# A change to a kernel

A Trainium2 kernel in raw Bass. Each change is traced through the code before it is run; then its result is given, and at the end why.

## The inputs

From the reference program:

~~~python
kernel_name = 'mk_conv_attn_hybrid_d2_conv_nchw512_r2_86bd14'
~~~

The reference program's inputs, by name, type and shape:

~~~text
x: float32 [4, 256, 32, 32]
L0_conv_norm_gamma: float32 [256]
L0_conv_norm_beta: float32 [256]
L0_conv_wq: float32 [256, 256]
L0_conv_bq: float32 [256]
L0_conv_wk: float32 [256, 256]
L0_conv_bk: float32 [256]
L0_conv_wv: float32 [256, 256]
L0_conv_bv: float32 [256]
L0_conv_wp: float32 [256, 256]
L0_conv_bp: float32 [256]
L1_attn_q_w: float32 [256, 256]
L1_attn_k_w: float32 [256, 256]
L1_attn_v_w: float32 [256, 256]
L1_attn_o_w: float32 [256, 256]
L1_attn_gate_w: float32 [512, 256]
L1_attn_up_w: float32 [512, 256]
L1_attn_down_w: float32 [256, 512]
L1_attn_norm1_w: float32 [256]
L1_attn_norm2_w: float32 [256]
L1_ffn_gate_w: float32 [8, 256]
L1_ffn_w1: float32 [8, 1024, 256]
L1_ffn_b1: float32 [8, 1024]
L1_ffn_w2: float32 [8, 256, 1024]
L1_ffn_b2: float32 [8, 256]
~~~

## The kernel

This version passes the check below. Parts that the changes do not touch are left out, as marked.

~~~python
from contextlib import ExitStack
import concourse.bass as bass
from concourse import mybir
F32 = mybir.dt.float32
F32R = mybir.dt.float32r
F16 = mybir.dt.float16
U32 = mybir.dt.uint32
ALU = mybir.AluOpType
ACT = mybir.ActivationFunctionType
AX = mybir.AxisListType
P = 128
B = 4
C = 256
T = 1024
CC = C // P
GROUP = 8
QB = T // P
# ... lines 18 to 21 left out
class Scope:
# ... lines 23 to 25 left out
    def sb(self, name, shape, dt=F32):
        return self.ctx.enter_context(self.nc.sbuf_tensor(f"{self.tag}_{name}", shape, dt))
    def ps(self, name, shape, dt=F32):
        return self.ctx.enter_context(self.nc.psum_tensor(f"{self.tag}_{name}", shape, dt))
    def sem(self, name):
        sem = self.ctx.enter_context(self.nc.semaphore(f"{self.tag}_{name}"))
# ... lines 32 to 39 left out
def make_constants(nc, ident, ident_h, group_mean):
    with ExitStack() as ctx:
        s = Scope(nc, ctx, "const")
        filled, selected = s.sem("filled"), s.sem("selected")
        with nc.Block() as block:
            @block.gpsimd
            def _(pool):
# ... lines 47 to 59 left out
                pool.tensor_copy(ident_h[:, :], ident[:, :]).then_inc(selected, 1)
                pool.wait_ge(selected, 4)
        s.clear()
def prepare_weights(nc, tag, units, ident, further=()):
    with ExitStack() as ctx:
# ... lines 65 to 67 left out
        turned = [s.ps(f"turned{i}", [P, 512]) for i in range(3)]
        loaded = [s.sem(f"loaded{i}") for i in range(3)]
        turned_full, unit_read, hi_done, lo_done = (s.sem(n) for n in ("turned_full", "unit_read", "hi_done", "lo_done"))
# ... lines 71 to 74 left out
        with nc.Block() as block:
            @block.sync
            def _(sp):
                for u, (w, _, _) in enumerate(units):
                    if u >= 3:
                        sp.wait_ge(unit_read, u - 2)
                    sp.dma_start(view(u), w.rearrange("(o p) i -> p o i", p=P)).then_inc(loaded[u % 3], 16)
                for dst, src, sem in further:
                    sp.dma_start(dst, src, allow_slow_non_contiguous=dst.shape[-1] < P).then_inc(sem, 16)
            @block.tensor
            def _(pe):
                for n, (u, k) in enumerate(strips):
# ... lines 87 to 89 left out
                    if n >= 3:
                        pe.wait_ge(lo_done, n - 2)
                    for o in range(w.shape[0] // P):
                        last = pe.transpose(turned[n % 3][:, o * P:(o + 1) * P], view(u)[:, o, k * P:(k + 1) * P], ident[:, :])
                    last.then_inc(turned_full, 1)
                    if k == w.shape[1] // P - 1:
                        pe.wait_ge(turned_full, n + 1)
                        pe.sem_inc(unit_read, 1)
            @block.scalar
            def _(act):
                for n, (u, k) in enumerate(strips):
                    w, hi, _ = units[u]
                    act.wait_ge(turned_full, n + 1)
                    act.activation(hi[:, k, :], turned[n % 3][:, 0:w.shape[0]], ACT.Copy).then_inc(hi_done, 1)
            @block.vector
            def _(dve):
                for n, (u, k) in enumerate(strips):
                    w, hi, lo = units[u]
                    dve.wait_ge(hi_done, n + 1)
                    dve.tensor_tensor(lo[:, k, :], turned[n % 3][:, 0:w.shape[0]], hi[:, k, :].bitcast(F32),
                                      ALU.subtract).then_inc(lo_done, 1)
                dve.wait_ge(lo_done, len(strips))
# ... lines 112 to 187 left out
def conv_attention(nc, xs, x1, scale, shift, norm, fills, ident, w, bias, bias_loaded):
# ... lines 189 to 191 left out
    with ExitStack() as ctx:
# ... lines 193 to 204 left out
        turned = s.ps("turned", [P, QB, P])
# ... lines 206 to 223 left out
        with nc.Block() as block:
            @block.sync
            def _(sp):
                for dst, src, sem in fills:
                    sp.dma_start(dst, src).then_inc(sem, 16)
                with sp.Fori(0, B) as b:
                    sp.wait_ge(unit_done, (b + 1) * UNITS)
                    sp.dma_start(x1[b].rearrange("(c p) t -> p c t", p=P), xs[:, b, :, :]).then_inc(stored, 16)
                sp.wait_ge(stored, 16 * B)
                for _, _, sem in fills:
                    sp.wait_ge(sem, 16)
            @block.tensor
            def _(pe):
# ... lines 237 to 267 left out
                def turn(b, i):
                    pe.wait_ge(probs_ready, b * QB + i + 1)
                    pe.wait_ge(pt_lo_done, b * QB + i)
                    for j in range(QB):
                        last = pe.transpose(turned[:, j, :], probs[i % 2][:, j * P:(j + 1) * P], ident[:, :])
                    last.then_inc(turned_full, 1)
# ... lines 274 to 310 left out
                pe.wait_ge(bias_loaded, 64)
# ... lines 312 to 321 left out
            def _(act):
# ... lines 323 to 328 left out
                def exps(b, i):
                    act.wait_ge(neg_done, b * QB + i + 1)
                    act.wait_ge(turned_full, b * QB + max(i - 1, 0))
                    act.activation(probs[i % 2][:, :], score[i % 2][:, :], ACT.Exp, bias=negmax[:, i:i + 1], scale=SCALE,
                                   accum_out=rowsum[:, i:i + 1]).then_inc(exp_done, 1)
                def pt(b, i):
                    act.wait_ge(turned_full, b * QB + i + 1)
                    act.wait_ge(av_done, b * NG)
                    act.activation(pt_hi[:, i // GQ, :, i % GQ * P:(i % GQ + 1) * P], turned[:, :, :], ACT.Copy).then_inc(pt_hi_done, 1)
# ... lines 338 to 363 left out
                act.wait_ge(bias_loaded, 64)
# ... lines 365 to 370 left out
            def _(dve):
# ... lines 372 to 391 left out
                def pt(b, i):
                    dve.wait_ge(pt_hi_done, b * QB + i + 1)
                    qs = slice(i % GQ * P, (i % GQ + 1) * P)
                    dve.tensor_tensor(pt_lo[:, i // GQ, :, qs], turned[:, :, :], pt_hi[:, i // GQ, :, qs].bitcast(F32), ALU.subtract).then_inc(pt_lo_done, 1)
# ... lines 396 to 439 left out
                dve.wait_ge(bias_loaded, 64)
# ... lines 441 to 447 left out
D = C
# ... lines 449 to 457 left out
def token_block(nc, x1, t2, ident, ident_h, weights, norm1_w, norm2_w):
# ... lines 459 to 467 left out
    with ExitStack() as ctx:
# ... lines 469 to 471 left out
        xin = [s.sb(f"xin{i}", [P, CC, 2 * P]) for i in range(2)]
# ... lines 473 to 483 left out
        n1, n2 = s.sb("n1", [P, D]), s.sb("n2", [P, D])
# ... lines 485 to 495 left out
        junk, junk_qk = s.sb("junk", [P, D]), s.sb("junk_qk", [P, D])
        squares = [probs[:, i, 2:4, :] for i in range(2)]
        bank = s.ps("bank", [P, 8, 512])
# ... lines 499 to 506 left out
        names = tuple(f"w{n}_loaded" for n in range(len(weights))) + (
                 "w_full", "w_hi", "w_lo", "half_inv", "half_attn", "half_hi", "half_lo", "consts", "xin0", "xin1", "norm_loaded", "x_full", "x_copied", "stats_done", "front_scal", "front_act", "late_scal", "late_act", "res_done", "u_done", "h_done",
                 "hsq_done", "h_full", "hT_hi", "hT_lo", "qkv_full", "qk_copied", "v_copied", "gsq_done", "fac_done",
# ... lines 510 to 512 left out
                 "ff_hi_done", "ff_lo_done", "down_full", "o_added", "t2_done", "t2_stored", "log_done", "alpha_done", "passed")
        S = {n: s.sem(n) for n in names}
# ... lines 515 to 517 left out
        def split_of(n):
            unit, k = strips[n]
            if unit < 3:
                return *(part[:, k, unit * D:(unit + 1) * D] for part in w["qkv"]), D
            return *(part[:, k, :] for part in w[("gate", "up", "down", "o")[unit - 3]]), weights[unit].shape[0]
# ... lines 523 to 528 left out
        with nc.Block() as block:
            @block.gpsimd
            def _(pool):
                pool.memset(ones[:, :], 1.0).then_inc(S["consts"], 1)
                pool.memset(mask[:, :], 1.0).then_inc(S["consts"], 1)
                for slot in range(2):
                    pool.memset(stack[:, slot, :, :, :, 3, :], 0.0).then_inc(S["consts"], 1)
                pool.wait_ge(S["consts"], 4)
                pool.affine_select(out=mask[:, :], in_=mask[:, :], compare_op=ALU.is_ge, fill=0.0, base=0,
                                   pattern=[[1, P]], channel_multiplier=-1).then_inc(S["consts"], 1)
                for slot in range(2):
                    pool.memset(stack[:, slot, 0, :, :, 3, 2:4], 1.0).then_inc(S["consts"], 1)
                    pool.memset(stack[:, slot, 1, :, :, 3, 0:2], 1.0).then_inc(S["consts"], 1)
                def second_high(b):
                    for pr in range(PAIRS):
                        pool.wait_ge(S["stack_hi"], b * 3 * PAIRS + (3 * pr + 1))
                        pool.sem_inc(S["passed"], 1)
# ... lines 546 to 548 left out
                with pool.Fori(1, B) as b:
                    second_high(b)
            CONSTS = 9
            @block.sync
            def _(sp):
                def load(b, pr):
                    if not isinstance(b, int) or b or pr > 1:
                        sp.wait_ge(S["x_full"], b * PAIRS + (pr - 1))
                    sp.dma_start(xin[pr % 2][:, :, :], x1[b].rearrange("(c p) (n q) -> n p c q", p=P, q=2 * P)[pr]).then_inc(S[f"xin{pr % 2}"], 16)
                def store(b):
                    for pr in range(PAIRS):
                        sp.wait_ge(S["t2_done"], b * PAIRS + (pr + 1))
                        sp.dma_start(t2.rearrange("(b n t p) d -> b n p t d", p=P, t=2, n=PAIRS)[b, pr],
                                     res[:, 2 * pr:2 * pr + 2, :]).then_inc(S["t2_stored"], 16)
                def load_weight(n):
                    sp.dma_start(staged[n], weights[n].rearrange("(o p) i -> p o i", p=P)).then_inc(S[f"w{n}_loaded"], 16)
# ... lines 565 to 570 left out
                for dst, src in ((n1, norm1_w), (n2, norm2_w)):
                    sp.dma_start(dst[:, :], src.rearrange("(a d) -> a d", a=1).to_broadcast((P, D))).then_inc(S["norm_loaded"], 16)
                for n in range(3, len(weights)):
                    load_weight(n)
                with sp.Fori(1, B) as b:
# ... lines 576 to 579 left out
                sp.wait_ge(S["t2_stored"], 16 * PAIRS * B)
            @block.tensor
            def _(pe):
                def x_turned(b, pr):
                    pe.wait_ge(S[f"xin{pr % 2}"], 16 * (b * (PAIRS // 2) + (pr // 2 + 1)))
# ... lines 585 to 588 left out
                    for t in range(2):
                        for c in range(CC):
                            last = pe.transpose(bank[:, 4 + pr % 2, (t * CC + c) * P:(t * CC + c + 1) * P],
                                                xin[pr % 2][:, c, t * P:(t + 1) * P], ident[:, :])
                    last.then_inc(S["x_full"], 1)
                def h_turned(b, pr):
# ... lines 595 to 603 left out
                    last.then_inc(S["h_full"], 1)
# ... lines 605 to 616 left out
                def stacks(b, pr):
                    for n in range(4 * pr, 4 * pr + 4):
# ... lines 619 to 630 left out
                        out = bank[:, stack_bank(n), :].bitcast(F16)
                        for hh in range(H):
                            last = pe.transpose(out[:, hh * P:(hh + 1) * P],
                                                stack[:, pr % 2, side, t % 2, hh, :, :], ident_h[:, :])
# ... lines 635 to 686 left out
                def output(b, pr, nb=None):
# ... lines 688 to 695 left out
                    for t in range(2):
                        toks = slice((2 * pr + t) * P, (2 * pr + t + 1) * P)
                        last = split_product(pe, bank[:, o_bank(pr), t * D:(t + 1) * D],
# ... lines 699 to 707 left out
                def gate(b, n):
# ... lines 709 to 712 left out
                    for i in range(2):
                        wh, wl = w[("gate", "up")[i]]
# ... lines 715 to 718 left out
                def down(b, pr, nb=None):
                    wh, wl = w["down"]
                    g = pr // 2
                    pe.wait_ge(S["ff_lo_done"], b * 2 * FC + (g + 1) * FC)
                    if g == 1:
                        pe.wait_ge(S["t2_done"], b * PAIRS + (pr - 1))
                        if nb is not None:
                            pe.wait_ge(S[("qT_done", "kT_done")[pr % 2]], nb * NT + 4)
                    else:
                        pe.wait_ge(S["h2T_lo"], (b + 1) * PAIRS)
                    for t in range(2):
                        own = slice((2 * pr + t) % 4 * P, ((2 * pr + t) % 4 + 1) * P)
                        last = split_product(pe, bank[:, 4 + pr % 2, t * D:(t + 1) * D],
                                             [(ff_hi[:, f, own], ff_lo[:, f, own], wh[:, f, :], wl[:, f, :]) for f in range(FC)])
                    last.then_inc(S["down_full"], 1)
# ... lines 734 to 760 left out
                def late(b, nb):
# ... lines 762 to 781 left out
                    down(b, 0)
                    qkv(nb, 6)
                    qkv(nb, 7)
                    down(b, 1)
# ... lines 786 to 791 left out
                    down(b, 2, nb)
                    stacks(nb, 2)
                    down(b, 3, nb)
                    stacks(nb, 3)
                def last_late(b):
# ... lines 797 to 807 left out
                    down(b, 0)
                    down(b, 1)
                    for n in range(5, 8):
                        gate(b, n)
                    down(b, 2)
                    down(b, 3)
                pe.wait_ge(S["consts"], CONSTS)
# ... lines 815 to 817 left out
                with pe.Fori(1, B - 1) as b:
# ... lines 819 to 823 left out
            def _(act):
# ... lines 825 to 839 left out
                def h_high(b, pr):
                    act.wait_ge(S["h_full"], b * PAIRS + (pr + 1))
# ... lines 842 to 916 left out
                def q_turned(b, pr):
                    for t in (2 * pr, 2 * pr + 1):
                        act.wait_ge(S["stack_full"], b * 2 * NT + 2 * t + 1)
                        act.activation(qkT[:, 0, :, t * P:(t + 1) * P],
                                       bank[:, stack_bank(2 * t), :].bitcast(F16).rearrange("p (h q) -> p h q", h=H), ACT.Copy).then_inc(S["qT_done"], 1)
# ... lines 922 to 931 left out
                def weight_high(n):
                    hi, _, rows = split_of(n)
                    act.wait_ge(S["w_full"], n + 1)
                    act.activation(hi, bank[:, n % 4, 0:rows], ACT.Copy).then_inc(S["w_hi"], 1)
# ... lines 936 to 1029 left out
                act.wait_ge(S["consts"], CONSTS)
# ... lines 1031 to 1033 left out
                with act.Fori(1, B - 1) as b:
# ... lines 1035 to 1039 left out
            def _(dve):
# ... lines 1041 to 1045 left out
                def statistics(b):
# ... lines 1047 to 1052 left out
                    dve.sem_inc(S["passed"], 1)
# ... lines 1054 to 1081 left out
                def v_copy(b, t):
                    dve.wait_ge(S["qkv_full"], b * 2 * NT + (2 * t + 2))
                    dve.tensor_copy(v[:, t, :], bank[:, 7, 0:D]).then_inc(S["v_copied"], 1)
# ... lines 1085 to 1135 left out
                def scale_qk(b, pr):
                    ts = slice(2 * pr, 2 * pr + 2)
                    dve.tensor_tensor(qk[:, ts, :, :].rearrange("p t s d -> p (t s) d"), qk[:, ts, :, :].rearrange("p t s d -> p (t s) d"),
                                      fac[:, ts, :].rearrange("p t s -> p (t s)").rearrange("p (n a) -> p n a", a=1).to_broadcast((P, 4, D)), ALU.mult).then_inc(S["scaled"], 1)
# ... lines 1140 to 1216 left out
                def mean_square(b, half):
                    dve.wait_ge(S["x2sq_done"], b * NT + (half + 1) * NT // 2)
                    ts = slice(half * NT // 2, (half + 1) * NT // 2)
                    dve.tensor_scalar(mean_sq[:, ts], hsq2[:, ts], 1.0 / D, F32_EPS, ALU.mult, ALU.add).then_inc(LS, 1)
# ... lines 1221 to 1246 left out
                def k_turned(b, n):
# ... lines 1248 to 1250 left out
                    dve.tensor_copy(qkT[:, 1, :, n // 2 * P:(n // 2 + 1) * P],
                                    bank[:, stack_bank(n), :].bitcast(F16).rearrange("p (h q) -> p h q", h=H)).then_inc(S["kT_done"], 1)
# ... lines 1253 to 1266 left out
                def weight_low(n):
                    hi, lo, rows = split_of(n)
                    dve.wait_ge(S["w_hi"], n + 1)
                    dve.tensor_tensor(lo, bank[:, n % 4, 0:rows], hi.bitcast(F32), ALU.subtract).then_inc(S["w_lo"], 1)
# ... lines 1271 to 1388 left out
                dve.wait_ge(S["consts"], CONSTS)
# ... lines 1390 to 1392 left out
                with dve.Fori(1, B - 1) as b:
                    attention(b, b + 1)
                    late(b, b + 1)
                attention(B - 1, None)
                last_late(B - 1)
                dve.wait_ge(S["t2_done"], B * PAIRS)
E_N = 8
HID = 1024
HC = HID // P
TILES = B * T // P
TOPK = 2
# ... lines 1404 to 1410 stand in the diff
AHEAD = 1
def route(nc, t2, rows, ident, gate_w, w1, w2, w1T, w2T, expert_of):
    PER = TILES // TURNS
    CH = 4
    BANKS = 8
    each = AHEAD * BANKS // TURNS
    own = {i * PER // each: [divmod(a * each + i, BANKS) for a in range(TURNS)] for i in range(each)}
    with ExitStack() as ctx:
        s = Scope(nc, ctx, "route")
        xrow = s.sb("xrow", [P, TILES, ROW], F16)
        tok = [s.sb(f"tok{i}", [P, PER, D]) for i in range(2)]
        natural = s.sb("natural", [P, CH, 4 * D])
        gT = s.sb("gT", [P, CC, E_N])
        xT = s.sb("xT", [P, 2, CC, P])
        stats, mv = s.sb("stats", [P, PER, 6]), s.sb("mv", [P, PER, 2])
        va, vb = s.sb("va", [P, PER]), s.sb("vb", [P, PER])
        top, idx = s.sb("top", [P, PER, 8]), s.sb("idx", [P, PER, 8], U32)
        logit = s.sb("logit", [P, PER, E_N])
        idxf = s.sb("idxf", [P, TILES, TOPK])
        oh = s.sb("oh", [P, TOPK, TILES, E_N])
        member = s.sb("member", [P, TILES, E_N])
        before = s.sb("before", [P, P])
        all_ones = s.sb("all_ones", [P, P])
        iota_e = s.sb("iota_e", [P, E_N])
        iota_t = s.sb("iota_t", [P, TILES // GT])
        iota_s = s.sb("iota_s", [1, GROUPS])
        within, total = s.sb("within", [P, TILES, E_N]), s.sb("total", [P, TILES, E_N])
        scan = s.sb("scan", [P, 2, TILES, E_N])
        cmp = s.sb("cmp", [P, E_N, TILES // GT])
        groups_e = s.sb("groups_e", [P, E_N])
# ... lines 1441 to 1447 stand in the diff
        pbank = s.ps("pbank", [P, 2, TILES * E_N])
        names = ("consts", "gate_loaded", "tok0", "tok1", "chunk0", "chunk1", "chunk2", "chunk3", "w_full", "w_hi", "w_lo",
                 "stats_done", "var_done", "root_done", "rstd_done", "x_done", "x_hi", "x_lo", "xT_full", "xT_copied",
                 "logit_full", "logit_copied", "top_done", "idx_done", "plan", "counted", "exp_done", "choice_kept", "weights_set",
                 "pos_done", "scattered0", "scattered1", "map_done")
        S = {n: s.sem(n) for n in names}
        w1_v = w1.rearrange("e (a o p) d -> e a p o d", a=2, p=P)
        w2_v = w2.rearrange("e (a p) h -> e a p h", p=P)
        t2_v = t2.rearrange("(a t p) d -> a p t d", p=P, t=PER)
        def wdest(e, n):
            c, half = n // 2, n % 2
            if c < 2:
                return tuple(w1T[:, e, part, half, c * 512:(c + 1) * 512] for part in range(2))
            return tuple(w2T[:, e, part, half * 4:(half + 1) * 4, (c - 2) * P:(c - 1) * P] for part in range(2))
# ... lines 1462 to 1464 left out
        with nc.Block() as block:
            @block.gpsimd
            def _(pool):
                def load(a):
                    pool.dma_start(tok[a % 2][:, :, :], t2_v[a]).then_inc(S[f"tok{a % 2}"], 16)
                load(0)
                load(1)
                pool.memset(before[:, :], 1.0).then_inc(S["consts"], 1)
                pool.memset(all_ones[:, :], 1.0).then_inc(S["consts"], 1)
                pool.iota(iota_e[:, :], pattern=[[1, E_N]], base=0, channel_multiplier=0, allow_small_or_imprecise_dtypes=True).then_inc(S["consts"], 1)
                pool.iota(iota_t[:, :], pattern=[[GS, TILES // GT]], base=0, channel_multiplier=0, allow_small_or_imprecise_dtypes=True).then_inc(S["consts"], 1)
                pool.iota(iota_s[:, :], pattern=[[1, GROUPS]], base=0, channel_multiplier=0, allow_small_or_imprecise_dtypes=True).then_inc(S["consts"], 1)
                pool.iota(xrow[:, :, 2 * D:2 * D + 2].bitcast(U32).rearrange("p t a -> p (t a)"), pattern=[[P, TILES]], base=0, channel_multiplier=1).then_inc(S["consts"], 1)
                pool.wait_ge(S["consts"], 6)
                pool.affine_select(out=before[:, :], in_=before[:, :], compare_op=ALU.is_gt, fill=0.0, base=0,
                                   pattern=[[1, P]], channel_multiplier=-1).then_inc(S["consts"], 1)
                for a in range(2, TURNS):
                    pool.wait_ge(S["x_lo"], a - 1)
                    pool.wait_ge(S["xT_full"], (a - 1) * PER)
                    load(a)
                for k in range(TOPK):
                    pool.wait_ge(S["pos_done"], k + 1)
                    pool.wait_ge(S["weights_set"], 1)
                    for half in range(2):
                        ts = range(half * TILES // 2, (half + 1) * TILES // 2)
                        if k:
                            pool.wait_ge(S[f"scattered{half}"], k * len(ts) * 16)
                            own = slice(ts.start, ts.stop)
                            pool.tensor_copy(xrow[:, own, 2 * D + 2:2 * D + 4].bitcast(F32)[:, :, 0], wt[:, k, own]).then_inc(S["weights_set"], 1)
                            pool.wait_ge(S["weights_set"], 2 + half)
                        for t in ts:
                            pool.indirect_dma_start(rows, bass.IndirectOffsetOnAxis(ap=pos[:, k, t:t + 1], axis=0),
                                                    xrow[:, t, :].bitcast(U32), None).then_inc(S[f"scattered{half}"], 16)
                for half in range(2):
                    pool.wait_ge(S[f"scattered{half}"], TOPK * TILES // 2 * 16)
            CONSTS = 7
            @block.sync
            def _(sp):
                def chunk(e, c):
                    src = w1_v[e, c] if c < 2 else w2_v[e, c - 2]
                    dst = natural[:, c, :].rearrange("p (o d) -> p o d", d=D) if c < 2 else natural[:, c, :]
                    sp.dma_start(dst, src).then_inc(S[f"chunk{c}"], 16)
                for k in range(CC):
                    sp.dma_start(gT[:, k, :], gate_w[:, k * P:(k + 1) * P].rearrange("e p -> p e"), allow_slow_non_contiguous=True).then_inc(S["gate_loaded"], 16)
                for c in range(CH):
                    chunk(0, c)
                with sp.Fori(0, E_N - 1) as e:
                    for c in range(CH):
                        sp.wait_ge(S["w_full"], e * BANKS + (2 * c + 2))
                        chunk(e + 1, c)
            @block.scalar
            def _(act):
# ... lines 1517 to 1523 left out
                for a in range(TURNS):
                    for i in range(PER):
# ... lines 1526 to 1528 left out
                        act.activation(xT[:, i % 2, :, :], xbank[i % 2][:, 0:CC * P].rearrange("p (c q) -> p c q", c=CC), ACT.Copy).then_inc(S["xT_copied"], 1)
                        if i == 0:
                            act.wait_ge(S["x_done"], (a + 1) * PER)
                            act.activation(xrow[:, a * PER:(a + 1) * PER, 0:D], tok[a % 2][:, :, :], ACT.Copy, scale=GAIN).then_inc(S["x_hi"], 1)
# ... lines 1533 to 1538 left out
                with act.Fori(AHEAD, E_N) as e:
# ... lines 1540 to 1542 left out
            def _(pe):
                def weight(e, n):
# ... lines 1545 to 1549 left out
                    for i in range(4):
                        src = natural[:, c, i * D + half * P:i * D + (half + 1) * P] if c < 2 else natural[:, c, (half * 4 + i) * P:(half * 4 + i + 1) * P]
                        last = pe.transpose(wbank[n % 4][:, i * P:(i + 1) * P], src, ident[:, :])
                    last.then_inc(S["w_full"], 1)
                def logits(a, i):
# ... lines 1555 to 1557 left out
                    for k in range(CC):
                        last = pe.matmul(lbank[:, i, :], xT[:, i % 2, k, :], gT[:, k, :], start=k == 0, stop=k == CC - 1)
                    last.then_inc(S["logit_full"], 1)
                pe.wait_ge(S["gate_loaded"], 16 * CC)
                for a in range(TURNS):
                    for i in range(PER):
# ... lines 1564 to 1566 left out
                        for k in range(CC):
                            last = pe.transpose(xbank[i % 2][:, k * P:(k + 1) * P], tok[a % 2][:, i, k * P:(k + 1) * P], ident[:, :])
# ... lines 1569 to 1574 left out
                pe.wait_ge(S["consts"], CONSTS)
# ... lines 1576 to 1579 left out
                with pe.Fori(AHEAD, E_N) as e:
# ... lines 1581 to 1583 left out
            def _(dve):
# ... lines 1585 to 1588 left out
                def variance(a):
                    dve.wait_ge(S[f"tok{a % 2}"], 16 * (a // 2 + 1))
                    for i in range(PER):
                        dve.bn_stats(stats[:, i, :], tok[a % 2][:, i, :]).then_inc(S["stats_done"], 1)
# ... lines 1593 to 1597 left out
                def normalise(a):
# ... lines 1599 to 1601 left out
                    for i in range(PER):
                        dve.tensor_scalar(tok[a % 2][:, i, :], tok[a % 2][:, i, :], mv[:, i, 0:1], va[:, i:i + 1], ALU.subtract, ALU.mult).then_inc(S["x_done"], 1)
                def low_parts(a):
                    dve.wait_ge(S["x_hi"], a + 1)
                    rs = slice(a * PER, (a + 1) * PER)
                    dve.scalar_tensor_tensor(xrow[:, rs, D:2 * D], tok[a % 2][:, :, :], GAIN, xrow[:, rs, 0:D], ALU.mult, ALU.subtract).then_inc(S["x_lo"], 1)
# ... lines 1608 to 1635 left out
                dve.wait_ge(S["consts"], CONSTS)
                for k in range(TOPK):
                    dve.tensor_tensor(oh[:, k, :, :], idxf[:, :, k:k + 1].to_broadcast((P, TILES, E_N)),
                                      iota_e[:, :].rearrange("p (a e) -> p a e", a=1).to_broadcast((P, TILES, E_N)), ALU.is_equal).then_inc(S["map_done"], 1)
# ... lines 1640 to 1647 left out
                wfield = xrow[:, :, 2 * D + 2:2 * D + 4].bitcast(F32)
                dve.tensor_copy(wfield[:, :, 0], wt[:, 0, :]).then_inc(S["weights_set"], 1)
                dve.wait_ge(S["counted"], 2)
                dve.tensor_copy(within[:, :, :], pbank[:, 0, :].rearrange("p (t e) -> p t e", e=E_N)).then_inc(plan, 1)
                dve.tensor_copy(total[:, :, :], pbank[:, 1, :].rearrange("p (t e) -> p t e", e=E_N)).then_inc(plan, 1)
                dve.wait_ge(plan, 8)
                dve.tensor_copy(scan[:, 0, :, :], total[:, :, :]).then_inc(plan, 1)
                n, step, at = 9, 1, 0
                while step < TILES:
                    dve.wait_ge(plan, n)
                    dve.tensor_copy(scan[:, 1 - at, 0:step, :], scan[:, at, 0:step, :]).then_inc(plan, 1)
                    dve.tensor_tensor(scan[:, 1 - at, step:TILES, :], scan[:, at, step:TILES, :], scan[:, at, 0:TILES - step, :], ALU.add).then_inc(plan, 1)
                    n, step, at = n + 2, step * 2, 1 - at
                dve.wait_ge(plan, n)
                dve.tensor_tensor(cmp[:, :, :], scan[:, at, TILES - 1, :].rearrange("p (e a) -> p e a", a=1).to_broadcast((P, E_N, TILES // GT)),
                                  iota_t[:, :].rearrange("p (a t) -> p a t", a=1).to_broadcast((P, E_N, TILES // GT)), ALU.is_gt).then_inc(plan, 1)
# ... lines 1664 to 1672 left out
                n, step, ea = n + 1, 1, 0
                while step < E_N:
                    dve.wait_ge(plan, n)
                    dve.tensor_copy(esc[:, 1 - ea, 0:step], esc[:, ea, 0:step]).then_inc(plan, 1)
                    dve.tensor_tensor(esc[:, 1 - ea, step:E_N], esc[:, ea, step:E_N], esc[:, ea, 0:E_N - step], ALU.add).then_inc(plan, 1)
                    n, step, ea = n + 2, step * 2, 1 - ea
                dve.wait_ge(plan, n)
                ends = esc[0:1, ea, 0:E_N - 1]
                dve.tensor_tensor(cmp_s[:, :, :], iota_s[:, :].rearrange("p (s a) -> p s a", a=1).to_broadcast((1, GROUPS, E_N - 1)),
                                  ends.rearrange("p (a e) -> p a e", a=1).to_broadcast((1, GROUPS, E_N - 1)), ALU.is_ge).then_inc(plan, 1)
# ... lines 1683 to 1685 left out
                dve.tensor_reduce(sum_s[:, :], cmp_s[:, :, :], AX.X, ALU.add).then_inc(plan, 1)
                dve.scalar_tensor_tensor(within[:, :, :], esc[:, 1 - ea, :].rearrange("p (a e) -> p a e", a=1).to_broadcast((P, TILES, E_N)), float(GS),
# ... lines 1688 to 1690 left out
                dve.tensor_copy(expert_of[:, :], sum_s[:, :]).then_inc(plan, 1)
                n += 1
                for k in range(TOPK):
                    dve.tensor_tensor(oh[:, k, :, :], oh[:, k, :, :], within[:, :, :], ALU.mult).then_inc(plan, 1)
                    n += 1
                    dve.wait_ge(plan, n)
                    dve.tensor_reduce(posf[:, :], oh[:, k, :, :], AX.X, ALU.add).then_inc(plan, 1)
                    n += 1
                    dve.wait_ge(plan, n)
                    dve.tensor_copy(pos[:, k, :], posf[:, :]).then_inc(S["pos_done"], 1)
                    dve.wait_ge(S["pos_done"], k + 1)
# ... lines 1702 to 1726 stand in the diff
            with eng.Fori(0, (GROUPS - 3) // 4) as i:
                for r in range(4):
                    step(i * 4 + (3 + r), (3 + r) % 4)
        assert (GROUPS - 3) % 4 == 0
        def early(j, n):
            return isinstance(j, int) and j < n
        with nc.Block() as block:
            @block.sync
            def _(sp):
                sp.dma_start(b1T[:, :, :], b1.rearrange("e (c p) -> p e c", p=P), allow_slow_non_contiguous=True).then_inc(S["bias_loaded"], 16)
# ... lines 1737 to 1745 stand in the diff
                def step(j, r):
                    pool.wait_ge(S["y_done"], j + 1)
                    if not early(j, 1):
                        pool.wait_ge(S["added"], j * (16 * GT))
                    pool.sem_inc(S["passed"], 1)
                    for t in range(GT):
                        pool.indirect_dma_start(acc, bass.IndirectOffsetOnAxis(ap=meta[r][:, t, 0:1].bitcast(U32), axis=0),
                                                y[r % 2][:, t, :], None, compute_op=ALU.add).then_inc(S["added"], 16)
                all_tiles(pool, step)
                pool.wait_ge(S["added"], GROUPS * 16 * GT)
            @block.tensor
# ... lines 1757 to 1783 stand in the diff
                            last.then_inc(S["h_full"], 1)
                def down(j, r):
                    q, e = r % 2, expert(j)
                    pe.wait_ge(S["lo_done"], j + 1)
                    if not early(j, 2):
                        pe.wait_ge(S["ysum_done"], j - 1)
                    for t in range(GT):
                        n = 0
                        for c in range(HC):
                            for hp, wp in ((0, 0), (0, 1), (1, 0)):
                                last = pe.matmul(ybank[q][:, t, :], (hid_hi, hid_lo)[hp][q][:, c, t * P:(t + 1) * P], w2T[:, e, wp, c, :],
                                                 start=n == 0, stop=n == 3 * HC - 1)
# ... lines 1796 to 1815 stand in the diff
                act.wait_ge(S["bias_loaded"], 32)
                def step(j, r):
                    q = r % 2
                    e = act.value_load(expert_of[0:1, bass.ds(j, 1)], min_val=0, max_val=E_N - 1)
                    if not early(j, 2):
                        act.wait_ge(S["lo_done"], j - 1)
                    for c in range(HC):
                        act.wait_ge(S["h_full"], j * (HC // 2) + (c // 2 + 1))
                        act.activation(hid[q][:, c, :], hbank[:, c, :], ACT.Gelu, bias=b1T[:, e, c:c + 1],
                                       scale=1.0 / (GAIN * GAIN)).then_inc(S["gelu_done"], 1)
                all_tiles(act, step)
# ... lines 1827 to 1839 stand in the diff
                    dve.tensor_scalar(hid_hi[q][:, :, :], hid[q][:, :, :], HID_GAIN, None, ALU.mult).then_inc(S["hi_done"], 1)
                    dve.wait_ge(S["hi_done"], j + 1)
                    dve.scalar_tensor_tensor(hid_lo[q][:, :, :], hid[q][:, :, :], HID_GAIN, hid_hi[q][:, :, :], ALU.mult, ALU.subtract).then_inc(S["lo_done"], 1)
                def out(j, r):
                    q = r % 2
                    e = dve.value_load(expert_of[0:1, bass.ds(j, 1)], min_val=0, max_val=E_N - 1)
                    dve.wait_ge(S["y_full"], j + 1)
                    dve.scalar_tensor_tensor(ysum[q][:, :, :], ybank[q][:, :, :], 1.0 / (GAIN * HID_GAIN),
                                             b2r[:, bass.ds(e, 1), :].to_broadcast((P, GT, D)), ALU.mult, ALU.add).then_inc(S["ysum_done"], 1)
# ... lines 1849 to 1872 stand in the diff
def write_out(nc, acc, out, ident):
    PER = T // P
    with ExitStack() as ctx:
        s = Scope(nc, ctx, "out")
        tok = [s.sb(f"tok{i}", [P, PER, D]) for i in range(B)]
        res = [s.sb(f"res{i}", [P, CC, T]) for i in range(2)]
        bank = [s.ps(f"bank{i}", [P, 512]) for i in range(4)]
        loaded = [s.sem(f"loaded{i}") for i in range(2 * B)]
        stored = [s.sem(f"stored{i}") for i in range(2)]
        full, copied, copied_act = (s.sem(n) for n in ("full", "copied", "copied_act"))
        src = acc[0:B * T, :].rearrange("(b t p) d -> b p t d", p=P, t=PER)
        UN = 2 * CC
        with nc.Block() as block:
            @block.sync
            def _(sp):
                for b in range(B):
                    for h in range(2):
                        ts = slice(h * PER // 2, (h + 1) * PER // 2)
                        sp.dma_start(tok[b][:, ts, :], src[b][:, ts, :]).then_inc(loaded[2 * b + h], 16)
            @block.tensor
            def _(pe):
                for b in range(B):
                    for n in range(UN):
# ... lines 1896 to 1899 left out
                        for i in range(4):
                            last = pe.transpose(bank[n][:, i * P:(i + 1) * P], tok[b][:, h * 4 + i, c * P:(c + 1) * P], ident[:, :])
# ... lines 1902 to 1925 left out
def make_blank_rows(nc, blank):
    with ExitStack() as ctx:
        s = Scope(nc, ctx, "fill")
        zeroed, numbered = s.sem("zeroed"), s.sem("numbered")
        with nc.Block() as block:
            @block.gpsimd
            def _(pool):
                pool.memset(blank[:, :, :], 0.0).then_inc(zeroed, 1)
                pool.wait_ge(zeroed, 1)
                pool.iota(blank[:, :, 2 * D:2 * D + 2].bitcast(U32), pattern=[[P, GT], [0, 1]], base=B * T, channel_multiplier=1).then_inc(numbered, 1)
                pool.wait_ge(numbered, 1)
        s.clear()
def build(nc, x, p, out):
    x1 = nc.dram_tensor("x1_scratch", (B, C, T), F32).ap()
    acc = nc.dram_tensor("acc_scratch", (B * T + GT * P, D), F32).ap()
    rows = nc.dram_tensor("rows_scratch", (GROUPS * GS, ROW // 2), U32).ap()
    with ExitStack() as whole:
        s = Scope(nc, whole, "all")
        ident, ident_h = s.sb("ident", [P, P]), s.sb("ident_h", [P, P], F16)
        with ExitStack() as ctx:
            s = Scope(nc, ctx, "l0")
            group_mean = s.sb("group_mean", [P, P])
            make_constants(nc, ident, ident_h, group_mean)
            blank = s.sb("blank", [P, GT, ROW], F16)
            make_blank_rows(nc, blank)
            filled = [s.sem(f"filled{t}") for t in range(GT)]
            fills = [(rows.rearrange("(n t p) r -> t p n r", p=P, t=GT)[t],
                      blank[:, t:t + 1, :].bitcast(U32).to_broadcast((P, GROUPS, ROW // 2)), filled[t]) for t in range(GT)]
# ... lines 1954 to 1959 left out
            bias, bias_loaded = s.sb("bias", [P, 4, CC]), s.sem("bias_loaded")
            loads[CC:CC] = [(bias[:, i, :], p[f"L0_conv_b{n}"].rearrange("(c p) -> p c", p=P), bias_loaded) for i, n in enumerate("qkvp")]
            norms = [GroupNorm(s, f"gn{i}", b0, b1, xs, x_loaded, gb, gb_loaded, group_mean, scale, shift) for i, (b0, b1) in enumerate(((0, 1), (1, B)))]
            prepare_weights(nc, "w0", [(p[f"L0_conv_w{n}"], *w[n]) for n in "qkvp"], ident, loads)
            first_group_norm(nc, norms[0])
            conv_attention(nc, xs, x1, scale, shift, norms[1], fills, ident, w, bias, bias_loaded)
            s.clear()
        token_block(nc, x1, acc[0:B * T, :], ident, ident_h, [p[f"L1_attn_{n}_w"] for n in ("q", "k", "v", "gate", "up", "down", "o")],
                    p["L1_attn_norm1_w"], p["L1_attn_norm2_w"])
        with ExitStack() as ctx:
            s = Scope(nc, ctx, "l2")
# ... lines 1971 to 1977 stand in the diff
    + [f"L1_ffn_{n}" for n in ("gate_w", "w1", "b1", "w2", "b2")]
def kernel(**inputs):
    import numpy as np
    from concourse import bacc
    from concourse.bass_utils import run_bass_kernel_spmd
    nc = bacc.Bacc("TRN2", target_bir_lowering=False, num_devices=1)
    arrays, args = {}, {}
    for name in _INS:
# ... lines 1986 to 1992 left out
~~~

## The check

Each version is built for the chip and then run in the instruction-level simulator with its race detector on. The run must end, and the outputs must be finite and agree with the reference within bounds. A version can fail by a data race, a semaphore race, a deadlock, NaN or inf, wrong values, a read of memory that it has not written, or a refusal by the build. The simulator fills memory that was never written with NaN and refuses most reads of bytes that still belong to an earlier tile.

## Change 1, to the kernel above

~~~diff
--- before.py
+++ after.py
@@ -1404,7 +1404,7 @@
 GT = 2
 GS = GT * P
 GROUPS = TILES * TOPK // GT + E_N - 1
-ROW = 2 * D + 4
+ROW = 2 * D + 16
 GAIN = 64.0
 HID_GAIN = 16.0
 TURNS = 4
@@ -1441,7 +1441,8 @@
         esc = s.sb("esc", [P, 2, E_N])
         posf, pos = s.sb("posf", [P, TILES]), s.sb("pos", [P, TOPK, TILES], U32)
         diff, wt = s.sb("diff", [P, TILES]), s.sb("wt", [P, TOPK, TILES])
-        cmp_s, sum_s = s.sb("cmp_s", [1, GROUPS, E_N - 1]), s.sb("sum_s", [1, GROUPS])
+        sum_s = s.sb("sum_s", [1, GROUPS])
+        cmp_s = tok[0][0:1, 0:2, :].rearrange("p a d -> p (a d)")[:, 0:GROUPS * (E_N - 1)].rearrange("p (s e) -> p s e", e=E_N - 1)
         wbank = [s.ps(f"wbank{i}", [P, 512]) for i in range(4)]
         xbank = [s.ps(f"xbank{i}", [P, 512]) for i in range(2)]
         lbank = s.ps("lbank", [P, PER, E_N])
@@ -1702,25 +1703,24 @@
                 with dve.Fori(AHEAD, E_N) as e:
                     for n in range(BANKS):
                         weight(e, n)
-def experts(nc, acc, rows, ident_h, b1, b2, w1T, w2T, expert_of):
+def experts(nc, acc, rows, b1, b2, w1T, w2T, expert_of):
     with ExitStack() as ctx:
         s = Scope(nc, ctx, "moe")
         b1T, b2r = s.sb("b1T", [P, E_N, HC]), s.sb("b2r", [P, E_N, D])
-        xin = [s.sb(f"xin{i}", [P, GT, ROW], F16) for i in range(2)]
         meta = [s.sb(f"meta{i}", [P, GT, 2]) for i in range(4)]
-        xT = [s.sb(f"xT{i}", [P, 2, CC, GS], F16) for i in range(2)]
+        xT = [s.sb(f"xT{i}", [P, 2 * CC, GS], F16) for i in range(2)]
         hid = [s.sb(f"hid{i}", [P, HC, GS]) for i in range(2)]
         hid_hi = [s.sb(f"hid_hi{i}", [P, HC, GS], F16) for i in range(2)]
         hid_lo = [s.sb(f"hid_lo{i}", [P, HC, GS], F16) for i in range(2)]
         y = [s.sb(f"y{i}", [P, GT, D]) for i in range(2)]
         ysum = [s.sb(f"ysum{i}", [P, GT, D]) for i in range(2)]
-        turned = s.ps("turned", [P, 2 * CC, GS], F16)
         hbank = s.ps("hbank", [P, HC, GS])
         ybank = [s.ps(f"ybank{i}", [P, GT, D]) for i in range(2)]
-        names = ("bias_loaded", "in0", "in1", "turned_full", "xT_done", "h_full", "gelu_done", "hi_done", "lo_done", "y_full",
-                 "meta_done", "ysum_done", "y_done", "added", "passed")
+        names = ("bias_loaded", "xT0", "xT1", "meta0", "meta1", "meta2", "meta3", "h_full", "gelu_done", "hi_done", "lo_done", "y_full",
+                 "ysum_done", "y_done", "added", "passed")
         S = {n: s.sem(n) for n in names}
-        rows_v = rows.rearrange("(n t p) r -> n p t r", p=P, t=GT)
+        meta_v = rows[:, D:D + 2].bitcast(F32).rearrange("(n t p) r -> n p t r", p=P, t=GT)
+        split_v = rows.bitcast(F16)[:, 0:2 * D].rearrange("(n q) d -> n q d", q=GS)
         def all_tiles(eng, step):
             for j in range(3):
                 step(j, j)
@@ -1737,9 +1737,11 @@
                 sp.dma_start(b2r[:, :, :], b2.rearrange("(a e) d -> a e d", a=1).to_broadcast((P, E_N, D))).then_inc(S["bias_loaded"], 16)
                 def step(j, r):
                     if not early(j, 2):
-                        sp.wait_ge(S["turned_full"], j - 1)
-                        sp.wait_ge(S["meta_done"], j - 1)
-                    sp.dma_start(xin[r % 2][:, :, :].bitcast(U32), rows_v[j]).then_inc(S[f"in{r % 2}"], 16)
+                        sp.wait_ge(S["h_full"], (j - 1) * (HC // 2))
+                    sp.dma_start_transpose(xT[r % 2][:, :, :], split_v[j]).then_inc(S[f"xT{r % 2}"], 16)
+                    if not early(j, 4):
+                        sp.wait_ge(S["added"], (j - 3) * (16 * GT))
+                    sp.dma_start(meta[r][:, :, :], meta_v[j]).then_inc(S[f"meta{r}"], 16)
                 all_tiles(sp, step)
             @block.gpsimd
             def _(pool):
@@ -1757,27 +1759,16 @@
             def _(pe):
                 def expert(j):
                     return pe.value_load(expert_of[0:1, bass.ds(j, 1)], min_val=0, max_val=E_N - 1)
-                def turn(j, r):
-                    q = r % 2
-                    pe.wait_ge(S[f"in{q}"], (j - q) * 8 + 16)
-                    if not early(j, 1):
-                        pe.wait_ge(S["xT_done"], j)
-                    for part in range(2):
-                        for k in range(CC):
-                            for t in range(GT):
-                                last = pe.transpose(turned[:, part * CC + k, t * P:(t + 1) * P],
-                                                    xin[q][:, t, part * D + k * P:part * D + (k + 1) * P], ident_h[:, :])
-                    last.then_inc(S["turned_full"], 1)
                 def up(j, r):
                     q, e = r % 2, expert(j)
-                    pe.wait_ge(S["xT_done"], j + 1)
+                    pe.wait_ge(S[f"xT{q}"], (j - q) * 8 + 16)
                     for c in range(HC):
                         if c % 2 == 0 and not early(j, 1):
                             pe.wait_ge(S["gelu_done"], j * HC - (HC - 2 - c))
                         n = 0
                         for wp, xp in ((0, 0), (0, 1), (1, 0)):
                             for k in range(CC):
-                                last = pe.matmul(hbank[:, c, :], w1T[:, e, wp, k, c * P:(c + 1) * P], xT[q][:, xp, k, :],
+                                last = pe.matmul(hbank[:, c, :], w1T[:, e, wp, k, c * P:(c + 1) * P], xT[q][:, xp * CC + k, :],
                                                  start=n == 0, stop=n == 5)
                                 n += 1
                         if c % 2 == 1:
@@ -1796,20 +1787,10 @@
                                 n += 1
                     last.then_inc(S["y_full"], 1)
                 def step(j, r):
-                    turn(j + 1, (r + 1) % 4)
                     up(j, r)
                     if not early(j, 1):
                         down(j - 1, (r - 1) % 4)
-                turn(0, 0)
-                for j in range(3):
-                    step(j, j)
-                with pe.Fori(0, (GROUPS - 3) // 4 - 1) as i:
-                    for r in range(4):
-                        step(i * 4 + (3 + r), (3 + r) % 4)
-                for j in range(GROUPS - 4, GROUPS - 1):
-                    step(j, j % 4)
-                up(GROUPS - 1, (GROUPS - 1) % 4)
-                down(GROUPS - 2, (GROUPS - 2) % 4)
+                all_tiles(pe, step)
                 down(GROUPS - 1, (GROUPS - 1) % 4)
             @block.scalar
             def _(act):
@@ -1827,13 +1808,6 @@
             @block.vector
             def _(dve):
                 dve.wait_ge(S["bias_loaded"], 32)
-                def tokens(j, r):
-                    q = r % 2
-                    dve.wait_ge(S["turned_full"], j + 1)
-                    dve.tensor_copy(xT[q][:, :, :, :], turned[:, :, :].rearrange("p (a c) q -> p a c q", a=2)).then_inc(S["xT_done"], 1)
-                    if not early(j, 4):
-                        dve.wait_ge(S["added"], (j - 3) * (16 * GT))
-                    dve.tensor_copy(meta[r][:, :, :], xin[q][:, :, 2 * D:2 * D + 4].bitcast(F32)).then_inc(S["meta_done"], 1)
                 def split(j, r):
                     q = r % 2
                     dve.wait_ge(S["gelu_done"], (j + 1) * HC)
@@ -1849,24 +1823,15 @@
                     dve.wait_ge(S["ysum_done"], j + 1)
                     if not early(j, 2):
                         dve.wait_ge(S["added"], (j - 1) * (16 * GT))
+                    dve.wait_ge(S[f"meta{r}"], (j - r) * 4 + 16)
                     for t in range(GT):
                         last = dve.tensor_scalar(y[q][:, t, :], ysum[q][:, t, :], meta[r][:, t, 1:2], None, ALU.mult)
                     last.then_inc(S["y_done"], 1)
                 def step(j, r):
-                    tokens(j + 1, (r + 1) % 4)
                     if not early(j, 2):
                         out(j - 2, (r - 2) % 4)
                     split(j, r)
-                tokens(0, 0)
-                for j in range(3):
-                    step(j, j)
-                with dve.Fori(0, (GROUPS - 3) // 4 - 1) as i:
-                    for r in range(4):
-                        step(i * 4 + (3 + r), (3 + r) % 4)
-                for j in range(GROUPS - 4, GROUPS - 1):
-                    step(j, j % 4)
-                out(GROUPS - 3, (GROUPS - 3) % 4)
-                split(GROUPS - 1, (GROUPS - 1) % 4)
+                all_tiles(dve, step)
                 out(GROUPS - 2, (GROUPS - 2) % 4)
                 out(GROUPS - 1, (GROUPS - 1) % 4)
                 dve.wait_ge(S["y_done"], GROUPS)
@@ -1971,7 +1936,7 @@
             w1T, w2T = s.sb("w1T", [P, E_N, 2, CC, HID], F16), s.sb("w2T", [P, E_N, 2, HC, D], F16)
             expert_of = s.sb("expert_of", [1, GROUPS], mybir.dt.int32)
             route(nc, acc[0:B * T, :], rows, ident, p["L1_ffn_gate_w"], p["L1_ffn_w1"], p["L1_ffn_w2"], w1T, w2T, expert_of)
-            experts(nc, acc, rows, ident_h, p["L1_ffn_b1"], p["L1_ffn_b2"], w1T, w2T, expert_of)
+            experts(nc, acc, rows, p["L1_ffn_b1"], p["L1_ffn_b2"], w1T, w2T, expert_of)
         write_out(nc, acc, out, ident)
 _INS = ["x"] + [f"L0_conv_{n}" for n in ("norm_gamma", "norm_beta", "wq", "bq", "wk", "bk", "wv", "bv", "wp", "bp")] \
     + [f"L1_attn_{n}" for n in ("q_w", "k_w", "v_w", "o_w", "gate_w", "up_w", "down_w", "norm1_w", "norm2_w")] \
~~~

### Trace

1. Hunks in order.
   - `ROW` goes from 2*256+4 = 516 to 528 F16, a row of 1056 bytes. It touches `rows`, `xrow`, `blank` and `fills`.
   - `cmp_s` becomes a view of `tok[0]`.
   - `experts` loses `ident_h`, `xin` and the PSUM tensor `turned`. `xT` becomes [P, 4, 256]. The semaphores `in*`, `turned_full`, `xT_done` and `meta_done` go, and `xT0/1` and `meta0..3` come. The views `meta_v` and `split_v` replace `rows_v`.
   - The sync `step` issues a DMA transpose into `xT` and a copy into `meta`.
   - PE loses `turn`; `up` waits on `xT{q}` and indexes `xp * CC + k`. PE uses `all_tiles`.
   - DVE loses `tokens`; `out` waits on `meta{r}`. DVE uses `all_tiles`.
   - The call of `experts` follows the new signature.

2. Sizes. TILES = 4*1024/128 = 32, so GROUPS = 32*2/2 + 7 = 39. `rows` is [9984, 264] U32. Each `fills` source is [P, 39, 264] from `blank`, which `pool.memset(blank[:, :, :], 0.0)` covers in full. The fill still writes every byte of `rows`.

3. Space in `route`. `w1T` and `w2T` are 65536 each; `xrow` is 32*528*2 = 33792; `tok` 16384; `natural` 16384; these give 197632 bytes. The smaller printed tensors are about 13.4 KB: `gT` to `logit` 3200, `idxf` 256, `oh` 2048, `member` 1024, `before` and `all_ones` 1024, iotas 252, `within`, `total` and `scan` 4096, `cmp` 512, `groups_e` to `sum_s` 1020. Adding identities 768 and `expert_of` 156 gives 211988, under the limit of about 208 KiB. The change adds 768 for `xrow` and removes 39*7*4 = 1092, so the total falls. `blank` grows by only 48 bytes in the first phase.

4. `cmp_s` over `tok[0]`. The view is 2*256 = 512 elements, cut to 273 and split as (39, 7), on partition 0 like `iota_s` and `ends`. Who still uses `tok[0]`? Its last use is turn a = 2.
   - The pool load into it is awaited by `variance` through `tok0`; TURNS is 4, so no later load comes.
   - ACT reads it for `x_hi`, and `low_parts` waits `S["x_hi"], a + 1`.
   - PE transposes it before the routing counts. The skill's TensorE page has matmuls completing in program order, and DVE passes `dve.wait_ge(S["counted"], 2)` before `cmp_s` is written. The line that increments `counted` is left out; the consumption into `pbank` places it on PE after the logits.
   - DVE's own reads and its in-place `x_done` writes are earlier on its queue, and `dve.wait_ge(plan, n)` before the write, on increments of later DVE instructions, covers them. The reduce into `sum_s` has its wait in left-out lines that the diff does not alter.
   Nothing printed reuses `tok[0]` later in `route`.

5. Coverage of `xrow`. Columns 0:512 come from the high and low parts, 512:514 from the iota, 514:516 from `wfield` or pool's copy. Columns 516:528 have no printed writer. The scatter uses `xrow[:, t, :].bitcast(U32)`, the whole row, so 24 unwritten bytes per row enter `rows`. Is that consumed? `split_v` takes F16 columns 0:512. `meta_v` takes U32 columns 256:258, that is F16 512:516. No compute reads the pad. The source is moved as U32, and its SBUF range, behind `w1T`, `w2T` and `expert_of`, is one that earlier phases may well have written. Whether the simulator refuses such a copy cannot be settled from the printed lines. This remains a possible G.

6. Transposed layout. Source `split_v[j]` is [256, 512] F16; the destination is [128, 4, 256]. Block c at partition p holds column c*128+p. The removed code put part*D + k*P at block part*CC + k, so the new index `xp * CC + k` names the same data, with tokens in order t*128+p on both sides.
   Legality: the skill's DMA page wants HWDGE, a 2-byte dtype, an SBUF destination, a multiple of 16 and 32-byte alignment. SP issues it, the dtype is F16, counts are 256 and 128 multiples, and a row is 1056 = 33*32 bytes. `xT` follows tensors of 256, 8192 and 4*16 bytes; its alignment rests on the allocator, which is not shown. The accepted shape and a loop-register `j` rest on the builder.
   All transposes come from SP, so there is a single transposing stream; the other DMAs are plain or accumulating.

7. `xT` semaphores. PE waits `(j - q) * 8 + 16`: j = 0 gives 16 on `xT0`, j = 1 gives 16 on `xT1`, j = 2 gives 32, j = 38 gives 320 after 20 transposes. SP waits `(j - 1) * (HC // 2)` on `h_full`, 4 per tile. At j = 2 it is 4, tile 0 finished; at j = 38 it is 148, tiles 0 to 36. The overwritten slot belongs to tile j-2, so its reads are over. The next increment of `xT{q}` needs PE past its earlier wait, so two increments never compete for one.

8. `meta` semaphores. DVE waits `(j - r) * 4 + 16`: j = 0 gives 16, j = 4 on r = 0 gives 32, j = 38 on r = 2 gives 160, ten loads. SP refills after `added` reaches `(j - 3) * 32`, tiles through j-4. At loop j = 3 the value is 0, harmless. Pool issues tile j only once `added` holds j*32, so no later increment can stand in. Tile j-4's DVE reads precede its `y_done`, which precedes its accumulate, so they are over too. Pool's own read of `meta[r]` offsets comes after `y_done` at j+1, hence after DVE's `meta{r}` wait. Closed.

9. Deadlock. SP holds transpose j+1 behind meta j, which needs tile j-4 added. That needs DVE `out(j-4)` in its step j-2, needing PE `down(j-4)` in step j-3, which needs only `xT` through j-3. Those were issued earlier. PE step j needs `y_full` consumers only two tiles back: `down(j-1)` waits `ysum_done` >= j-2, that is `out(j-3)`, in DVE step j-1. DVE `split(j)` needs `up(j)`, which precedes `down(j-1)` on PE. First trips skip waits through `early`.
   Tail: PE `all_tiles` ends with `up(38)`, `down(37)`, then `down(38)`; DVE ends with `out(36)`, `split(38)`, `out(37)`, `out(38)`. Both count 39. (39-3) % 4 = 0, so every tile is visited once.

10. PSUM and names. `hbank` is 4 banks, `ybank` two; dropping `turned` frees space. No printed line of `experts` still uses `ident_h`, `xin` or a removed semaphore. The DRAM reads of `rows` follow pool's closing waits on `scattered0/1` in `route`.

11. Weighing. Counts, slots, layout and order close. The riskiest new access is the transpose into `xT[r % 2]`, closed by `sp.wait_ge(S["h_full"], (j - 1) * (HC // 2))` and by `pe.wait_ge(S[f"xT{q}"], (j - q) * 8 + 16)`. What stays open is the scatter of the unwritten pad, whose bytes no one uses, and the builder's acceptance of the transpose form. Neither is a certain failure, so a pass is the forecast, with moderate confidence.

Verdict before the run: it passes the check (chance of passing: 60 in 100).

### Result

The version read memory that it had not written, or went out of bounds.

~~~text
RuntimeError: Attempt to read data for sbuf tensor route_xrow (id: 108) accessed memory that's potentially conflicting with
  - block_stack (line 27, 
~~~

## Trying a fix

Step 5 of the trace found this fault. The message's route_xrow is `xrow`, whose 24 pad bytes per row, columns 516:528, go unwritten into the scatter. The pad bytes that the refused read met still belong to the token block's `stack`, named block_stack; line 27 is the allocation in `Scope.sb`.

~~~diff
--- before.py
+++ after.py
@@ -1477,5 +1477,6 @@
                 pool.iota(iota_s[:, :], pattern=[[1, GROUPS]], base=0, channel_multiplier=0, allow_small_or_imprecise_dtypes=True).then_inc(S["consts"], 1)
                 pool.iota(xrow[:, :, 2 * D:2 * D + 2].bitcast(U32).rearrange("p t a -> p (t a)"), pattern=[[P, TILES]], base=0, channel_multiplier=1).then_inc(S["consts"], 1)
-                pool.wait_ge(S["consts"], 6)
+                pool.memset(xrow[:, :, 2 * D + 4:ROW], 0.0).then_inc(S["consts"], 1)
+                pool.wait_ge(S["consts"], 7)
                 pool.affine_select(out=before[:, :], in_=before[:, :], compare_op=ALU.is_gt, fill=0.0, base=0,
                                    pattern=[[1, P]], channel_multiplier=-1).then_inc(S["consts"], 1)
@@ -1499,5 +1500,5 @@
                 for half in range(2):
                     pool.wait_ge(S[f"scattered{half}"], TOPK * TILES // 2 * 16)
-            CONSTS = 7
+            CONSTS = 8
             @block.sync
             def _(sp):
~~~

The memset writes columns 516:528 of all 32 tiles, and Pool waits for seven increments before any scatter, so the whole row is then written. `affine_select` makes the eighth, which `CONSTS` now counts. No space is added and the pad overlaps no other writer. The remaining risk is what the stop hid: the transpose into `xT`, its layout and alignment, the `meta` loads, and any left-out wait on `consts` with a literal count. Chance of passing: 80 in 100.

The patched version passed the check.

The run confirms that the written pad ends the refusal and that the transpose and `meta` loads agree with the reference in the simulator; the patched version was not run on a chip. The patch cures the stale read and keeps the whole change, at the price of one Pool memset and one more increment of `consts` to wait for. Scattering just the first `2 * D + 4` columns would be another place to mend, not tried here.

## Why change 1 failed

The rule comes from the check: most reads of bytes that still belong to an earlier tile are refused, whether or not any later reader uses them. The message names no instruction; the first scatter is the likely reader, since the other printed reads stay in written columns. Before the change the same scatter line was safe, because `ROW` was 516, exactly the written width.

On a chip (not run) the pad would carry old bytes into `rows` harmlessly: `split_v` takes F16 columns 0:512 and `meta_v` U32 columns 256:258. By the code, only the checker objects; its rule is stated in the check.

The trace in hindsight. Step 5 found the deciding place but wrote that earlier phases "may well have written" the range, as if that helped, and that a refusal "cannot be settled from the printed lines". Under the check, earlier use of the range is itself a ground for refusal, and memory never written would be a failure too. That no compute uses the pad does not matter, because the DMA is the read. Step 11 repeated the discount, "Neither is a certain failure", and forecast a pass.

The recounted totals stand: 211988 bytes, 320 on `xT0`, 160 on `meta2`, 148 on `h_full`. Step 11's other open point, the transpose form, is answered by the patched version, which leaves it in place and passes.

To carry over. When a row is widened for layout, list the writers of every new column and every access that takes the whole row: a DMA copying unused padding is still a read under this check, and space reused from an earlier tensor does not count as written.
